# Cross-attention: context keys re-chunked from three overlapping blocks of 121 to blocks of 128, 128 and 105

A Trainium2 kernel in raw Bass, reviewed for correctness before it was run.

## The reference

~~~python
import numpy as np
import jax
import jax.numpy as jnp
def _softmax(x, axis=-1):
    return jax.nn.softmax(x, axis=axis)
def _gelu(x):
    return jax.nn.gelu(x, approximate=True)
def _silu(x):
    return jax.nn.silu(x)
def _sigmoid(x):
    return jax.nn.sigmoid(x)
def _layernorm(x, axis=-1, eps=1e-05):
    m = jnp.mean(x, axis=axis, keepdims=True)
    v = jnp.var(x, axis=axis, keepdims=True)
    return (x - m) / jnp.sqrt(v + eps)
def _scatter_add(tgt, idx, src, axis=0):
    return tgt.at[idx].add(src)
def _segment_sum(src, seg, n):
    return jax.ops.segment_sum(src, seg, n)
kernel_name = 'mk_decoder_postln_d1_seqx_r4_c05083'
def setup_inputs(seed: int=0):
    np.random.seed(seed)
    _w = jnp.asarray
    def _rec_inputs():
        import jax
        import jax.numpy as jnp
        _rk = jax.random.key(seed)
        x = -0.0002928 + 1 * jax.random.normal(jax.random.fold_in(_rk, 1), (16, 100, 256), jnp.float32)
        _lenS = 100 - jax.random.randint(jax.random.fold_in(_rk, 7), (16,), 0, max(1, 100 // 4) + 1, jnp.int32)
        _lenS2 = 361 - jax.random.randint(jax.random.fold_in(_rk, 8), (16,), 0, max(1, 361 // 4) + 1, jnp.int32)
        _ctx_1024P = jax.random.normal(jax.random.fold_in(_rk, 11), (16, 16, 256), jnp.float32)
        _ctx_1024c = jax.random.dirichlet(jax.random.fold_in(_rk, 511), 0.3 * jnp.ones((16,), jnp.float32), (16, 361))
        _ctx_1024t = jnp.einsum('bsk,bkd->bsd', _ctx_1024c, _ctx_1024P)
        _ctx_1024t = _ctx_1024t * jax.lax.rsqrt(jnp.mean(jnp.square(_ctx_1024t)) + 1e-12) * 0.953939
        ctx_1024 = -1.39393e-06 + 0.999914 * (_ctx_1024t + 0.3 * jax.random.normal(jax.random.fold_in(_rk, 611), (16, 361, 256), jnp.float32))
        return (x, ctx_1024)
    x, ctx_1024 = _rec_inputs()
    def _L0_attn_setup():
        import jax, jax.numpy as jnp
        import numpy as np
        B, L, D = (8, 512, 256)
        LEARNED = 64
        WINDOWS = (32.0, 64.0, 128.0, 256.0)
        def _forward(x, Wq, Wk, Wv, Wqkv, bqkv, Wop, W2, b2):
            dt = x.dtype
            Bs, Ls, Ds = x.shape
            windows = jnp.asarray(WINDOWS, dt)
            G = windows.shape[0]
            dh = Ds // G
            BIG = jnp.asarray(1e+18, dt)
            q_in = x @ Wq.T
            _k_unused = x @ Wk.T
            _v_unused = x @ Wv.T
            qkv = (q_in @ Wqkv.T + bqkv).reshape(Bs, Ls, 3, Ds)
            q = qkv[:, :, 0].reshape(Bs, Ls, G, dh)
            k = qkv[:, :, 1].reshape(Bs, Ls, G, dh)
            v = qkv[:, :, 2].reshape(Bs, Ls, G, dh)
            scale = jnp.asarray(1.0 / np.sqrt(Ls), dt)
            scores = jnp.einsum('blgd,bmgd->bglm', q, k) * scale
            h = jax.nn.relu(q_in) @ Wop.T
            dx = jax.nn.sigmoid(h @ W2.T + b2) * Ls
            dx_g = dx[:, None, :, :] + windows[None, :, None, None]
            idx = jnp.arange(Ls)
            dist = jnp.abs(idx[:, None] - idx[None, :]).astype(dt)
            win_mask = jnp.where(idx[None, :] < idx[:, None], BIG, dist)
            masked = jnp.where(win_mask[None, None] > dx_g, -BIG, scores)
            s2 = masked + scores
            attn = jax.nn.softmax(s2, axis=-1)
            out = jnp.einsum('bglm,bmgd->blgd', attn, v).reshape(Bs, Ls, Ds)
            return out
        key = jax.random.key(seed)
        ks = jax.random.split(key, 9)
        s = 0.02
        return {'x': jax.random.normal(ks[0], (B, L, D), jnp.float32), 'Wq': jax.random.normal(ks[1], (D, D), jnp.float32) * s, 'Wk': jax.random.normal(ks[2], (D, D), jnp.float32) * s, 'Wv': jax.random.normal(ks[3], (D, D), jnp.float32) * s, 'Wqkv': jax.random.normal(ks[4], (3 * D, D), jnp.float32) * s, 'bqkv': jnp.zeros((3 * D,), jnp.float32), 'Wop': jax.random.normal(ks[5], (LEARNED, D), jnp.float32) * s, 'W2': jax.random.normal(ks[6], (1, LEARNED), jnp.float32) * s, 'b2': jnp.zeros((1,), jnp.float32)}
    _L0_attn_all = _L0_attn_setup()
    _L0_attn_in = {k: v for k, v in _L0_attn_all.items() if k in ('Wq', 'Wk', 'Wv', 'Wqkv', 'bqkv', 'Wop', 'W2', 'b2')}
    del _L0_attn_all
    def _L0_xattn_setup():
        import jax, jax.numpy as jnp
        import numpy as np
        DIM = 256
        NUM_HEAD = 16
        DIM_HEAD = DIM // NUM_HEAD
        key = jax.random.key(seed)
        ks = jax.random.split(key, 11)
        B, S = (2, 512)
        s = 1.0 / np.sqrt(DIM)
        return {'query': jax.random.normal(ks[0], (B, S, DIM), jnp.float32), 'key': jax.random.normal(ks[1], (B, S, DIM), jnp.float32), 'value': jax.random.normal(ks[2], (B, S, DIM), jnp.float32), 'wq': jax.random.normal(ks[3], (DIM, DIM), jnp.float32) * s, 'bq': jax.random.normal(ks[4], (DIM,), jnp.float32) * s, 'wk': jax.random.normal(ks[5], (DIM, DIM), jnp.float32) * s, 'bk': jax.random.normal(ks[6], (DIM,), jnp.float32) * s, 'wv': jax.random.normal(ks[7], (DIM, DIM), jnp.float32) * s, 'bv': jax.random.normal(ks[8], (DIM,), jnp.float32) * s, 'wo': jax.random.normal(ks[9], (DIM, DIM), jnp.float32) * s, 'bo': jax.random.normal(ks[10], (DIM,), jnp.float32) * s}
    _L0_xattn_all = _L0_xattn_setup()
    _L0_xattn_in = {k: v for k, v in _L0_xattn_all.items() if k in ('wq', 'bq', 'wk', 'bk', 'wv', 'bv', 'wo', 'bo')}
    del _L0_xattn_all
    def _L0_ffn_setup():
        import jax, jax.numpy as jnp
        import numpy as np
        D, F, E, K = (256, 688, 8, 2)
        key = jax.random.key(seed)
        k0, k1, k2, k3, k4 = jax.random.split(key, 5)
        s = 0.02
        x = jax.random.normal(k0, (2, 128, D), jnp.float32)
        Ws = jax.random.normal(k1, (D, E), jnp.float32) * s
        bs = jnp.zeros((E,), jnp.float32)
        Wg = jax.random.normal(k2, (E, D, F), jnp.float32) * s
        Wu = jax.random.normal(k3, (E, D, F), jnp.float32) * s
        Wd = jax.random.normal(k4, (E, F, D), jnp.float32) * s
        return {'x': x, 'Ws': Ws, 'bs': bs, 'Wg': Wg, 'Wu': Wu, 'Wd': Wd}
    _L0_ffn_all = _L0_ffn_setup()
    _L0_ffn_in = {k: v for k, v in _L0_ffn_all.items() if k in ('Ws', 'bs', 'Wg', 'Wu', 'Wd')}
    del _L0_ffn_all
    return {'x': x, 'ctx_1024': ctx_1024, 'L0_attn_Wq': _L0_attn_in['Wq'], 'L0_attn_Wk': _L0_attn_in['Wk'], 'L0_attn_Wv': _L0_attn_in['Wv'], 'L0_attn_Wqkv': _L0_attn_in['Wqkv'], 'L0_attn_bqkv': _L0_attn_in['bqkv'], 'L0_attn_Wop': _L0_attn_in['Wop'], 'L0_attn_W2': _L0_attn_in['W2'], 'L0_attn_b2': _L0_attn_in['b2'], 'L0_xattn_wq': _L0_xattn_in['wq'], 'L0_xattn_bq': _L0_xattn_in['bq'], 'L0_xattn_wk': _L0_xattn_in['wk'], 'L0_xattn_bk': _L0_xattn_in['bk'], 'L0_xattn_wv': _L0_xattn_in['wv'], 'L0_xattn_bv': _L0_xattn_in['bv'], 'L0_xattn_wo': _L0_xattn_in['wo'], 'L0_xattn_bo': _L0_xattn_in['bo'], 'L0_ffn_Ws': _L0_ffn_in['Ws'], 'L0_ffn_bs': _L0_ffn_in['bs'], 'L0_ffn_Wg': _L0_ffn_in['Wg'], 'L0_ffn_Wu': _L0_ffn_in['Wu'], 'L0_ffn_Wd': _L0_ffn_in['Wd']}
def reference(x, ctx_1024, L0_attn_Wq, L0_attn_Wk, L0_attn_Wv, L0_attn_Wqkv, L0_attn_bqkv, L0_attn_Wop, L0_attn_W2, L0_attn_b2, L0_xattn_wq, L0_xattn_bq, L0_xattn_wk, L0_xattn_bk, L0_xattn_wv, L0_xattn_bv, L0_xattn_wo, L0_xattn_bo, L0_ffn_Ws, L0_ffn_bs, L0_ffn_Wg, L0_ffn_Wu, L0_ffn_Wd):
    import jax
    import jax.numpy as jnp
    def _L0_attn_ref(x, Wq, Wk, Wv, Wqkv, bqkv, Wop, W2, b2):
        import jax, jax.numpy as jnp
        import numpy as np
        B, L, D = (8, 512, 256)
        LEARNED = 64
        WINDOWS = (32.0, 64.0, 128.0, 256.0)
        def _forward(x, Wq, Wk, Wv, Wqkv, bqkv, Wop, W2, b2):
            dt = x.dtype
            Bs, Ls, Ds = x.shape
            windows = jnp.asarray(WINDOWS, dt)
            G = windows.shape[0]
            dh = Ds // G
            BIG = jnp.asarray(1e+18, dt)
            q_in = x @ Wq.T
            _k_unused = x @ Wk.T
            _v_unused = x @ Wv.T
            qkv = (q_in @ Wqkv.T + bqkv).reshape(Bs, Ls, 3, Ds)
            q = qkv[:, :, 0].reshape(Bs, Ls, G, dh)
            k = qkv[:, :, 1].reshape(Bs, Ls, G, dh)
            v = qkv[:, :, 2].reshape(Bs, Ls, G, dh)
            scale = jnp.asarray(1.0 / np.sqrt(Ls), dt)
            scores = jnp.einsum('blgd,bmgd->bglm', q, k) * scale
            h = jax.nn.relu(q_in) @ Wop.T
            dx = jax.nn.sigmoid(h @ W2.T + b2) * Ls
            dx_g = dx[:, None, :, :] + windows[None, :, None, None]
            idx = jnp.arange(Ls)
            dist = jnp.abs(idx[:, None] - idx[None, :]).astype(dt)
            win_mask = jnp.where(idx[None, :] < idx[:, None], BIG, dist)
            masked = jnp.where(win_mask[None, None] > dx_g, -BIG, scores)
            s2 = masked + scores
            attn = jax.nn.softmax(s2, axis=-1)
            out = jnp.einsum('bglm,bmgd->blgd', attn, v).reshape(Bs, Ls, Ds)
            return out
        return _forward(x, Wq, Wk, Wv, Wqkv, bqkv, Wop, W2, b2)
    def _L0_xattn_ref(query, key, value, wq, bq, wk, bk, wv, bv, wo, bo):
        import jax, jax.numpy as jnp
        import numpy as np
        DIM = 256
        NUM_HEAD = 16
        DIM_HEAD = DIM // NUM_HEAD
        B, S, _ = query.shape
        def proj(x, w, b):
            y = x @ w.T + b
            return y.reshape(B, -1, NUM_HEAD, DIM_HEAD).transpose(0, 2, 1, 3)
        Q = proj(query, wq, bq).astype(jnp.float32)
        K = proj(key, wk, bk).astype(jnp.float32)
        V = proj(value, wv, bv).astype(jnp.float32)
        energy = jnp.einsum('bhqd,bhkd->bhqk', Q, K) / np.sqrt(DIM_HEAD).astype(np.float32)
        attn = jax.nn.softmax(energy, axis=-1)
        out = jnp.einsum('bhqk,bhkd->bhqd', attn, V)
        out = out.transpose(0, 2, 1, 3).reshape(B, S, DIM)
        return out @ wo.T + bo
    def _L0_ffn_ref(x, Ws, bs, Wg, Wu, Wd):
        import jax, jax.numpy as jnp
        import numpy as np
        D, F, E, K = (256, 688, 8, 2)
        b, n, d = x.shape
        xt = x.reshape(-1, d)
        logits = xt @ Ws + bs
        topk_w, topk_idx = jax.lax.top_k(logits, K)
        topk_w = jax.nn.softmax(topk_w, axis=-1)
        combine = jnp.sum(jax.nn.one_hot(topk_idx, E, dtype=xt.dtype) * topk_w[..., None], axis=1)
        g = jnp.einsum('td,edf->tef', xt, Wg)
        u = jnp.einsum('td,edf->tef', xt, Wu)
        h = jax.nn.silu(g) * u
        y = jnp.einsum('tef,efd->ted', h, Wd)
        out = jnp.einsum('ted,te->td', y, combine)
        return out.reshape(b, n, d)
    x = _layernorm(x + _L0_attn_ref(x, L0_attn_Wq, L0_attn_Wk, L0_attn_Wv, L0_attn_Wqkv, L0_attn_bqkv, L0_attn_Wop, L0_attn_W2, L0_attn_b2), axis=-1)
    x = _layernorm(x + _L0_xattn_ref(x, ctx_1024, ctx_1024, L0_xattn_wq, L0_xattn_bq, L0_xattn_wk, L0_xattn_bk, L0_xattn_wv, L0_xattn_bv, L0_xattn_wo, L0_xattn_bo), axis=-1)
    x = _layernorm(x + _L0_ffn_ref(x, L0_ffn_Ws, L0_ffn_bs, L0_ffn_Wg, L0_ffn_Wu, L0_ffn_Wd), axis=-1)
    return x
_drawn_inputs = setup_inputs
def setup_inputs(seed=0):
    import zlib
    import numpy as np
    out = dict(_drawn_inputs(seed))
    spreads = {'L0_attn_bqkv': (0.0, 0.1), 'L0_ffn_bs': (0.0, 0.799)}
    factors = {'L0_attn_Wop': 8.0,
     'L0_attn_W2': 8.0,
     'L0_xattn_bq': 4.609,
     'L0_xattn_bk': 8.0,
     'L0_ffn_Ws': 3.382,
     'L0_ffn_Wg': 2.913,
     'L0_ffn_Wu': 2.882,
     'L0_ffn_Wd': 2.877}
    for name, (base, spread) in spreads.items():
        noise = np.random.default_rng([zlib.crc32(name.encode()), seed]).standard_normal(out[name].shape)
        drawn = base * np.exp(spread * noise) if base else spread * noise
        out[name] = jnp.asarray(drawn.astype(out[name].dtype))
    for name, factor in factors.items():
        out[name] = (out[name] * factor).astype(out[name].dtype)
    return out
~~~

## The kernel before

This version passed the check below.

Parts that the change does not touch are left out, as marked.

~~~python
from contextlib import ExitStack
import numpy as np
import concourse.bass as bass
from concourse import mybir
F32 = mybir.dt.float32
BF16 = mybir.dt.bfloat16
U32 = mybir.dt.uint32
I32 = mybir.dt.int32
ALU = mybir.AluOpType
ACT = mybir.ActivationFunctionType
AX_X = mybir.AxisListType.X
P = 128
NB, L, D = 16, 100, 256
T = NB * L
KC = D // P
EPS = 1e-5
G, DG = 4, 64
WINDOWS = (32.0, 64.0, 128.0, 256.0)
NW = sum(w < L - 1 for w in WINDOWS)
PAIRS = NB // 2
BIG = 1e18
CTX = 361
H, DH = 16, 16
NCH = 3
CH = (CTX - 1) // NCH
CM = CH + 1
KQ = CTX + L
SLOTS = 6
PARTS = 3
SR = SLOTS * DH
VW = DH + 1
VC = 32
HG = P // VC
NG = H // HG
HH = H // 2
NX = 3
MR = PARTS * HH
MS = slice(SR, SR + MR)
E, F = 8, 688
TILES = (2 * T) // P + E - 1
FH = F // 2
FC = (F + P - 1) // P
FP = FC * P
class Step:
    def __init__(self, i, c):
        self.i, self.c = i, c
    def __add__(self, k):
        return Step(self.i, self.c + k)
    def __sub__(self, k):
        return Step(self.i, self.c - k)
    @property
    def n(self):
        return 2 * self.i + self.c
    @property
    def half(self):
        return self.i + self.c // 2
    @property
    def par(self):
        return self.c % 2
def wait(eng, sem, count):
    if not isinstance(count, int) or count > 0:
        eng.wait_ge(sem, count)
def stand(eng, waits_met):
    eng.sem_inc(waits_met, 1)
def self_attention(nc, ps, ident, x, xT, wqT, wqkvT, bqk, bqkv, wop, w2T, b2, cross,
                   x1d, x1Td):
    with ExitStack() as ctx:
        def sb(name, shape, dt=F32):
            return ctx.enter_context(nc.sbuf_tensor(name, shape, dt))
        def sem(name):
            return ctx.enter_context(nc.semaphore(name))
# ... lines 72 to 86 left out
        qkT = sb("qkT", [P, 4, L2])
        va = [sb(f"va{u}", [L, 2, G, DG + 1]) for u in range(2)]
        dist = sb("dist", [L, L])
        mask = sb("mask", [L, 2, 2, 2, L])
# ... lines 91 to 95 left out
        mx = sb("mx", [L, 2, G])
        pr = sb("pr", [L, 2, G * L])
        prT = sb("prT", [L, 2, G * L])
        rc = sb("rc", [L, 2, G, 1])
# ... lines 100 to 128 left out
        B_QIN, B_QK, B_V, B_S, B_PV = 0, 1, 3, 4, 6
        N_W = 4 * 16
        with nc.Block() as block:
# ... lines 132 to 174 left out
            def _(pool):
# ... lines 176 to 185 left out
                for u in range(2):
                    pool.memset(va[u][:, :, :, DG:DG + 1], 1.0).then_inc(consts, 1)
                pool.memset(mhalf[:, :], -0.5).then_inc(consts, 1)
                pool.wait_ge(id_set, 3)
# ... lines 190 to 214 left out
                for u in range(2):
                    pool.memset(cross.va[u][:, :, :, DH:VC], 1.0).then_inc(cva_set, 1)
                for g in range(1, PAIRS):
                    add_bias(g)
# ... lines 219 to 222 left out
            def _(pe):
                def q_in(g):
                    if g == 0:
                        pe.wait_ge(wq_in, 16)
                        pe.wait_ge(xT_in, 16)
                    else:
                        pe.wait_ge(xT_rest_in, 16)
                    wait(pe, dx_ev, g)
# ... lines 231 to 270 left out
                def turn_probs(g):
                    for hp in range(2):
                        pe.wait_ge(p_ok, 2 * g + hp + 1)
                        for c in range(4):
                            mm = pe.transpose(ps[0:L, B_S + hp, c * L:(c + 1) * L], pr[:, hp, c * L:(c + 1) * L],
                                              ident[0:L, 0:L])
                        mm.then_inc(pT_mm, 1)
                def weigh_values(g):
# ... lines 279 to 281 left out
                    for u in range(2):
                        for h in range(G):
                            mm = pe.matmul(ps[0:L, B_PV + u, h * (DG + 1):(h + 1) * (DG + 1)],
                                           prT[:, h % 2, (2 * u + h // 2) * L:(2 * u + h // 2 + 1) * L],
                                           va[g % 2][:, u, h, :], start=True, stop=True)
                        mm.then_inc(pv_mm, 1)
                def turn_x1(g):
# ... lines 289 to 327 left out
            def _(act):
# ... lines 329 to 343 left out
                def v_out(g):
                    act.wait_ge(v_mm, g + 1)
                    wait(act, pv_mm, 2 * g - 2)
                    act.activation(va[g % 2][:, :, :, 0:DG], ps[0:L, B_V, :].rearrange("p (u h d) -> p u h d", u=2, h=G),
                                   ACT.Copy).then_inc(v_ev, 1)
                def window_out(g):
                    act.wait_ge(dx_mm, g + 1)
                    wait(act, thr_step, 2 * g)
                    act.activation(edx[:, :], ps[0:L, B_QIN, 2 * L2:2 * L2 + 2], ACT.Exp, bias=negb2[:, 0:1],
                                   scale=-1.0).then_inc(dx_ev, 1)
                def exps(g, u):
                    act.wait_ge(s2_ok, 2 * g + u + 1)
                    wait(act, pT_mm, 2 * g - 1 + u)
                    act.activation(pr[:, u, :], s2[:, u, :, :].rearrange("p h l -> p (h l)"), ACT.Exp).then_inc(p_ok, 1)
                def x1T_copy(g):
                    act.wait_ge(xT_mm, g + 1)
# ... lines 360 to 434 left out
                        dve.wait_ge(s_mm, n + 1)
                        wait(dve, p_ok, n - 1)
                        dve.scalar_tensor_tensor(out=s2[:, hp, :, :],
                                                 in0=ps[0:L, B_S + hp, 0:G * L].rearrange("p (h l) -> p h l", h=G),
                                                 scalar=2.0 * float(np.float32(1.0 / np.sqrt(L))),
                                                 in1=mask[:, hp, :, :, :].rearrange("p u b l -> p (u b) l"), op0=ALU.mult, op1=ALU.add).then_inc(s2_step, 1)
                        dve.wait_ge(s2_step, 2 * n + 1)
                        dve.tensor_reduce(mx[:, hp, :], s2[:, hp, :, :], AX_X, ALU.max).then_inc(s2_step, 1)
                        dve.wait_ge(s2_step, 2 * n + 2)
                        dve.tensor_tensor(s2[:, hp, :, :], s2[:, hp, :, :],
                                          mx[:, hp, :].unsqueeze(2).to_broadcast([L, G, L]),
                                          ALU.subtract).then_inc(s2_ok, 1)
                relu(0)
                dve.wait_ge(own_ok, 1)
                dve.tensor_copy(cross.own_keys(0), cross.own_heads()).then_inc(own_rows_ok, 1)
                for g in range(PAIRS + 1):
                    if g >= 1:
                        softmax_in(g - 1)
                    if g == 0:
                        dve.wait_ge(consts, 7)
                    if g < PAIRS:
                        masks(g)
                    if g >= 1:
                        normalise(g - 1)
                    if g + 1 < PAIRS:
                        relu(g + 1)
class CrossOperands:
    def __init__(self, nc, ctx, ctxT, wqT, wkT, wvT, woT, bqk, bv, bo, ws):
        def sb(name, shape):
            return ctx.enter_context(nc.sbuf_tensor(name, shape, F32, side="right"))
        self.wq = sb("cwq_sb", [P, KC, D])
        self.wk = sb("cwk_sb", [P, KC, D])
        self.wv = sb("cwv_sb", [P, KC, D])
        self.wo = sb("cwo_sb", [P, KC, D])
        self.ws = sb("ws_sb", [P, KC, E])
        self.bqk = sb("cbqk_sb", [P, 2 * KC])
        self.bv = sb("cbv_sb", [P, KC])
        self.bo = sb("bo_bc", [L, D])
        self.cx = [sb(f"cx{u}", [P, KC, CTX]) for u in range(NX)]
        self.st = [ctx.enter_context(nc.sbuf_tensor(f"st{u}", [SR + MR, H, KQ], BF16, side="right")) for u in range(NX)]
        self.own = sb("own", [SR + MR, H])
        self.va = [sb(f"cva{u}", [CM, NCH, H, VC]) for u in range(2)]
        self.sources = ((self.wk, wkT), (self.wq, wqT), (self.wv, wvT), (self.wo, woT), (self.ws, ws),
                        (self.bqk, bqk), (self.bv, bv), (self.bo, bo.partition_broadcast(L)),
                        *((self.cx[u], ctxT[u]) for u in range(NX)))
        self.LOADS = len(self.sources)
    def find_own(self, pool, step, found):
        pool.memset(self.own[MS, :], 0.0).then_inc(step, 1)
        o = self.own[MS, :].rearrange("p (u h) -> p u h", u=2)
        for r in range(PARTS):
            pool.wait_ge(step, r + 1)
            sel = pool.affine_select(out=o, in_=o, compare_op=ALU.not_equal, fill=1.0, base=-r * HH,
                                     pattern=[[0, 2], [-1, HH]], channel_multiplier=1)
            sel.then_inc(step if r < PARTS - 1 else found, 1)
    def own_keys(self, u):
        return self.st[u][MS, :, 0:CTX]
    def own_heads(self):
        return self.own[MS, :].unsqueeze(2).to_broadcast([MR, H, CTX])
    def load(self, eng, landed):
        for tile, source in self.sources:
            whole = tile[:, :, :] if len(tile.shape) == 3 else tile[:, :]
            eng.dma_start(whole, source).then_inc(landed, 16)
def cross_attention(nc, ps, ident, ctxT, cross, x1d, x1Td, x2d, accd, LG, wg, wu, WG, WU):
    with ExitStack() as ctx:
        def sb(name, shape, dt=F32):
            return ctx.enter_context(nc.sbuf_tensor(name, shape, dt, side="right"))
        def sem(name):
            return ctx.enter_context(nc.semaphore(name))
        wq_sb, wk_sb, wv_sb, wo_sb, ws_sb = cross.wq, cross.wk, cross.wv, cross.wo, cross.ws
        bqk_sb, bv_sb, bo_bc, cx, st, va = cross.bqk, cross.bv, cross.bo, cross.cx, cross.st, cross.va
        bq4 = sb("bq4", [P, KC])
        bvr = sb("bvr", [P, KC, L])
        cbc = sb("cbc", [L, D])
        negid = sb("negid", [L, L], BF16)
        mhalf = sb("mhalf2", [L, 1])
        x1T_sb = [sb(f"x1T_sb{u}", [P, KC, L]) for u in range(2)]
        x1_sb = sb("x1_sb", [L, D])
        x1b = sb("x1b", [L, D])
        kf = sb("kf", [P, KC, KQ])
        rf = sb("rf", [P, KC, KQ])
        parts = sb("parts", [P, KC, SLOTS, KQ], BF16)
        pr = sb("cpr", [CM, 2 * HG, NCH * L])
        oT = sb("oT", [P, NG, L])
        mx = sb("cmx", [L, 2, HH])
        mxr = sb("mxr", [L, 2, HH])
        mxp = sb("mxp", [L, 2, SR + MR], BF16)
        rc = sb("crc", [L, H, 1])
        at = sb("at", [L, D])
        atT = sb("atT", [P, KC, L])
        xr = sb("cxr", [L, D])
        stats = sb("cstats", [L, 6])
        mv = sb("cmv", [L, 2])
        ve = sb("cve", [L, 1])
        rstd = sb("crstd", [L, 1])
        x2 = sb("x2", [L, D])
        x2T = sb("x2T", [P, KC, L])
        names = ("ones_set c_step c_mm c_ok k_mm q_mm k_ev q_ev k1_ok hi_ok r_ok k2_ok k3_ok "
                 "v_mm v_ev s_mm max_ok t_mm exp_ok pv_mm oT_ev o_mm rc_ok at_ok aT_mm aT_ev wo_mm x1b_ok wo_rd st_ok mv_ok "
                 "ve_ok rstd_ok x2_ok x2_out x2T_mm x2T_ev lg_mm lg_ev x1_in").split()
        (ones_set, c_step, c_mm, c_ok, k_mm, q_mm, k_ev, q_ev, k1_ok, hi_ok, r_ok, k2_ok,
         k3_ok, v_mm, v_ev, s_mm, max_ok, t_mm, exp_ok, pv_mm, oT_ev, o_mm, rc_ok, at_ok, aT_mm, aT_ev, wo_mm, x1b_ok,
         wo_rd, st_ok, mv_ok, ve_ok, rstd_ok, x2_ok, x2_out, x2T_mm, x2T_ev, lg_mm, lg_ev,
         x1_in) = [sem("c_" + n) for n in names]
        cx_in = [sem(f"cx_in{u}") for u in range(NX)]
        experts_in = sem("experts_in")
        x1T_in = [sem(f"cx1T_in{u}") for u in range(2)]
        kq_in = [sem(f"kq_in{u}") for u in range(2)]
        mxp_step = [sem(f"mxp_step{u}") for u in range(2)]
        mxp_ok = [sem(f"mxp_ok{u}") for u in range(2)]
        mT_mm = [sem(f"mT_mm{u}") for u in range(2)]
        mT_ev = [sem(f"mT_ev{u}") for u in range(2)]
        M0, M1, M2, B_O, B_S, B_T = 0, 1, 2, 3, 4, 6
        def stages(i):
            return 0 <= i + 2 < NB, 0 <= i + 1 < NB, 0 <= i < NB, 0 <= i - 1 < NB
        ITER = range(-2, NB + 1)
        with nc.Block() as block:
            @block.sync
            def _(sp):
                def load_ctx(b):
                    sp.dma_start(cx[b % NX][:, :, :], ctxT[b, :, :, :]).then_inc(cx_in[b % NX], 16)
                def load_x1T(b):
                    sp.dma_start(x1T_sb[b % 2][:, :, :], x1Td[b, :, :, :]).then_inc(x1T_in[b % 2], 16)
                def load_x1(b):
                    sp.dma_start(x1_sb[:, :], x1d[b, :, :]).then_inc(x1_in, 16)
                def stack(b, half):
                    sp.wait_ge(k3_ok, 2 * b + half + 1)
                    sp.wait_ge(hi_ok, 2 * b + half + 1)
                    wait(sp, t_mm, H * (b - NX) + HH * (half + 1))
                    wait(sp, kq_in[half], 16 * SLOTS * b)
                    hs = slice(half * HH, (half + 1) * HH)
                    for s in range(SLOTS):
                        sp.dma_start(st[b % NX][s:SR:SLOTS, hs, :], parts[:, half, s, :]).then_inc(kq_in[half], 16)
                load_x1T(0)
                load_x1T(1)
                for i in ITER:
# ... lines 570 to 579 left out
                    if t:
                        W, w = ((WG, wg), (WU, wu))[i % 2]
                        sp.dma_start(W[:, :, i // 2, :], w[i // 2, :, :].rearrange("(k p) f -> p k f", p=P))\
                            .then_inc(experts_in, 16)
                    if NX <= i + 4 < NB:
                        sp.wait_ge(v_mm, 2 * (i + 1) + 2)
                        load_ctx(i + 4)
# ... lines 587 to 593 left out
            def _(pool):
# ... lines 595 to 611 left out
                def copy_first(b, m):
                    pool.wait_ge(k1_ok, 2 * b + m + 1)
                    pool.tensor_copy(parts[:, m, 0:3:2, 0:CTX], parts[:, m, 4:5, 0:CTX].to_broadcast([P, 2, CTX]))
                    pool.tensor_copy(parts[:, m, 3:6:2, CTX:KQ],
                                     parts[:, m, 4:5, CTX:KQ].to_broadcast([P, 2, L])).then_inc(hi_ok, 1)
                for i in ITER:
                    kq, s, t, tail = stages(i)
                    if t:
                        split_maximum(i, 1)
                    if kq:
                        copy_first(i + 2, 0)
                    if tail:
                        pool.wait_ge(x1_in, 16 * i)
                        wait(pool, wo_rd, i - 1)
                        pool.wait_ge(c_ok, 1)
                        pool.tensor_tensor(x1b[:, :], x1_sb[:, :], cbc[:, :], ALU.add).then_inc(x1b_ok, 1)
                    if kq:
                        copy_first(i + 2, 1)
                    if s:
                        split_maximum(i + 1, 0)
                    if tail:
                        pool.wait_ge(mv_ok, i)
                        pool.tensor_scalar(ve[:, :], mv[:, 1:2], EPS, None, ALU.add).then_inc(ve_ok, 1)
                        pool.wait_ge(ve_ok, i)
                        pool.tensor_tensor(rstd[:, :], ve[:, :], mhalf[:, :], ALU.pow).then_inc(rstd_ok, 1)
            @block.tensor
            def _(pe):
                pe.wait_ge(ones_set, 3)
                pe.wait_ge(c_step, 2)
                for k in range(KC):
                    mm = pe.matmul(ps[0:L, B_O, 0:D], bvr[:, k, :], wo_sb[:, k, :], start=(k == 0), stop=(k == KC - 1))
                mm.then_inc(c_mm, 1)
                pe.wait_ge(c_ok, 1)
                def query_scores(b, h):
                    half, hh = divmod(h, HH)
                    if hh == 0:
                        pe.wait_ge(kq_in[half], 16 * SLOTS * (b + 1))
                    wait(pe, max_ok, H * b + h - 1)
                    pe.matmul(ps[0:L, B_S + h % 2, 0:CTX], st[b % NX][0:SR, h, CTX:KQ], st[b % NX][0:SR, h, 0:CTX],
                              start=True, stop=True).then_inc(s_mm, 1)
                def key_scores(b, h):
                    half, hh = divmod(h, HH)
                    if hh == 0:
                        pe.wait_ge(mT_ev[half], b + 1)
                    wait(pe, exp_ok, H * b + h - 1)
                    for c in range(NCH):
                        mm = pe.matmul(ps[0:CM, B_T + h % 2, c * L:(c + 1) * L],
                                       st[b % NX][:, h, c * CH:c * CH + CM], st[b % NX][:, h, CTX:KQ],
                                       start=True, stop=True)
                    mm.then_inc(t_mm, 1)
                def weigh_values(b, g):
                    pe.wait_ge(exp_ok, H * b + HG * (g + 1))
                    if g == 0:
                        wait(pe, oT_ev, b)
                        pe.wait_ge(v_ev, 2 * b + 2)
                    for c in range(NCH):
                        n = CH if c < NCH - 1 else CM
                        for j in range(HG):
                            h = HG * g + j
                            mm = pe.matmul(ps[j * VC:(j + 1) * VC, B_O, g * L:(g + 1) * L], va[b % 2][0:n, c, h, :],
                                           pr[0:n, h % (2 * HG), c * L:(c + 1) * L], start=(c == 0), stop=(c == NCH - 1))
                    mm.then_inc(pv_mm, 1)
                def turn_maximum(b, half):
                    pe.wait_ge(mxp_ok[half], b + 1)
                    if half == 0:
                        bank = M1
                        pe.wait_ge(v_ev, 2 * b + 1)
                    else:
                        bank = M2
                        pe.wait_ge(q_ev, min(b + 3, NB))
                        wait(pe, lg_ev, b - 1)
                    pe.matmul(ps[0:SR + MR, bank, 0:L], mxp[:, half, :],
                              negid[:, :], start=True, stop=True).then_inc(mT_mm[half], 1)
                def keys(b, m):
                    if m == 0:
                        wait(pe, cx_in[b % NX], 16 * (b // NX))
                        wait(pe, x2T_ev, b - 3)
                    else:
                        wait(pe, mT_ev[0], b - 1)
                    for k in range(KC):
                        mm = pe.matmul(ps[:, M0 + m, 0:CTX], wk_sb[:, k, m * P:(m + 1) * P], cx[b % NX][:, k, :],
                                       start=(k == 0), stop=(k == KC - 1))
                    mm.then_inc(k_mm, 1)
                def queries(b):
                    pe.wait_ge(x1T_in[b % 2], 16 * (b // 2 + 1))
                    wait(pe, lg_ev, b - 3)
                    for m in range(KC):
                        for k in range(KC):
                            mm = pe.matmul(ps[:, M2, m * L:(m + 1) * L], wq_sb[:, k, m * P:(m + 1) * P],
                                           x1T_sb[b % 2][:, k, :], start=(k == 0), stop=(k == KC - 1))
                    mm.then_inc(q_mm, 1)
                def values(b, c):
                    if c == 0:
                        pe.wait_ge(k_ev, min(2 * b + 4, 2 * NB))
                        wait(pe, mT_ev[0], b)
                    if c == 2:
                        pe.wait_ge(q_ev, min(b + 2, NB))
                        wait(pe, mT_ev[1], b)
                    bank, o = (M1, c * D) if c < 2 else (M2, 0)
                    for k in range(KC):
                        mm = pe.matmul(ps[0:CM, bank, o:o + D], cx[b % NX][:, k, c * CH:c * CH + CM], wv_sb[:, k, :],
                                       start=(k == 0), stop=(k == KC - 1))
                    if c > 0:
                        mm.then_inc(v_mm, 1)
                def turn_weighed(b):
                    pe.wait_ge(oT_ev, b + 1)
                    pe.wait_ge(k_ev, min(2 * b + 7, 2 * NB))
                    for g in range(NG):
                        mm = pe.transpose(ps[0:L, M0, g * P:(g + 1) * P], oT[:, g, :], ident[:, :])
                    mm.then_inc(o_mm, 1)
                def turn_attended(b):
                    pe.wait_ge(at_ok, b + 1)
                    for k in range(KC):
                        mm = pe.transpose(ps[:, M0, k * L:(k + 1) * L], at[:, k * P:(k + 1) * P], ident[0:L, 0:L])
                    mm.then_inc(aT_mm, 1)
                def project(b):
                    pe.wait_ge(aT_ev, b + 1)
                    for k in range(KC):
                        mm = pe.matmul(ps[0:L, M0, 0:D], atT[:, k, :], wo_sb[:, k, :],
                                       start=(k == 0), stop=(k == KC - 1))
                    mm.then_inc(wo_mm, 1)
                def turn_x2(b):
                    pe.wait_ge(x2_ok, b + 1)
                    for k in range(KC):
                        mm = pe.transpose(ps[:, M0, k * L:(k + 1) * L], x2[:, k * P:(k + 1) * P], ident[0:L, 0:L])
                    mm.then_inc(x2T_mm, 1)
                def logits(b):
                    pe.wait_ge(x2T_ev, b + 1)
                    pe.wait_ge(v_ev, min(2 * b + 6, 2 * NB))
                    pe.wait_ge(mT_ev[1], min(b + 2, NB))
                    for k in range(KC):
                        mm = pe.matmul(ps[0:L, M2, 0:E], x2T[:, k, :], ws_sb[:, k, :],
                                       start=(k == 0), stop=(k == KC - 1))
                    mm.then_inc(lg_mm, 1)
                for i in ITER:
                    kq, s, t, tail = stages(i)
                    if kq and not t:
                        wait(pe, k_ev, 2 * (i + 2))
                        wait(pe, q_ev, i + 2)
                        keys(i + 2, 0)
                        queries(i + 2)
                        keys(i + 2, 1)
# ... lines 754 to 760 left out
                        if h == 1 and kq and t:
                            queries(i + 2)
                        if h == 2 and tail:
                            weigh_values(i - 1, NG - 1)
                        if h == 3 and kq and t:
                            keys(i + 2, 1)
                        if h == 4 and tail:
                            turn_weighed(i - 1)
                        if h == 4 and t:
                            turn_maximum(i, 1)
                        if h == 5 and t:
                            weigh_values(i, 0)
                        if h == 6 and tail:
                            turn_attended(i - 1)
                        if h == 7 and s:
                            values(i + 1, 0)
                        if h == 8 and tail:
                            project(i - 1)
                        if h == 9 and t:
                            weigh_values(i, 1)
                        if h == 10 and s:
                            values(i + 1, 1)
                        if h == 11 and s:
                            values(i + 1, 2)
                        if h == 12 and s:
                            turn_maximum(i + 1, 0)
                        if h == 13 and t:
                            weigh_values(i, 2)
                        if h == 14 and tail:
                            turn_x2(i - 1)
                        if h == 15 and tail:
                            logits(i - 1)
            @block.scalar
            def _(act):
                act.wait_ge(ones_set, 3)
                act.mul(bq4[:, :], bqk_sb[:, 0:KC], 1.0 / np.sqrt(DH)).then_inc(c_step, 1)
                act.wait_ge(c_ok, 1)
                def exps(b, h):
                    act.wait_ge(t_mm, H * b + h + 1)
                    if h % HG == 0:
                        wait(act, pv_mm, NG * b + h // HG - 1)
                    act.activation(pr[:, h % (2 * HG), :], ps[0:CM, B_T + h % 2, 0:NCH * L], ACT.Exp).then_inc(exp_ok, 1)
                def maximum_out(b, half):
                    act.wait_ge(mT_mm[half], b + 1)
                    bank = M1 if half == 0 else M2
                    act.activation(st[b % NX][MS, half * HH:(half + 1) * HH, CTX:KQ],
                                   ps[MS, bank, 0:L].unsqueeze(1).to_broadcast([MR, HH, L]), ACT.Copy).then_inc(mT_ev[half], 1)
                def keys_out(b, m):
                    act.wait_ge(k_mm, 2 * b + m + 1)
                    wait(act, r_ok, 2 * b - 1 + m)
                    act.activation(kf[:, m, 0:CTX], ps[:, M0 + m, 0:CTX], ACT.Identity,
                                   bias=bqk_sb[:, KC + m:KC + m + 1]).then_inc(k_ev, 1)
                def queries_out(b):
                    act.wait_ge(q_mm, b + 1)
                    wait(act, r_ok, 2 * b)
                    for m in range(KC):
                        cp = act.activation(kf[:, m, CTX:KQ], ps[:, M2, m * L:(m + 1) * L], ACT.Identity,
                                            bias=bq4[:, m:m + 1], scale=1.0 / np.sqrt(DH))
                    cp.then_inc(q_ev, 1)
                def second_part(b, m):
                    act.wait_ge(r_ok, 2 * b + m + 1)
                    act.activation(parts[:, m, 1:4:2, 0:CTX], rf[:, m:m + 1, 0:CTX].to_broadcast([P, 2, CTX]), ACT.Copy)
                    act.activation(parts[:, m, 1:3, CTX:KQ], rf[:, m:m + 1, CTX:KQ].to_broadcast([P, 2, L]),
                                   ACT.Copy).then_inc(k2_ok, 1)
                def values_out(b, c):
                    if c == 0:
                        act.wait_ge(v_mm, 2 * b + 1)
                        wait(act, pv_mm, NG * (b - 1))
                        act.activation(va[b % 2][:, 0:2, :, 0:DH],
                                       ps[0:CM, M1, :].rearrange("p (c h d) -> p c h d", c=2, h=H),
                                       ACT.Copy).then_inc(v_ev, 1)
                    else:
                        act.wait_ge(v_mm, 2 * b + 2)
                        act.activation(va[b % 2][:, 2, :, 0:DH],
                                       ps[0:CM, M2, 0:D].rearrange("p (h d) -> p h d", h=H),
                                       ACT.Copy).then_inc(v_ev, 1)
                def weighed_out(b):
                    act.wait_ge(pv_mm, NG * (b + 1))
                    act.activation(oT[:, :, :], ps[:, B_O, 0:NG * L].rearrange("p (g l) -> p g l", g=NG),
                                   ACT.Copy).then_inc(oT_ev, 1)
                def attended_out(b):
                    act.wait_ge(aT_mm, b + 1)
                    act.activation(atT[:, :, :], ps[:, M0, 0:KC * L].rearrange("p (k l) -> p k l", k=KC),
                                   ACT.Copy).then_inc(aT_ev, 1)
                def x2T_out(b):
                    act.wait_ge(x2T_mm, b + 1)
                    act.activation(x2T[:, :, :], ps[:, M0, 0:KC * L].rearrange("p (k l) -> p k l", k=KC),
                                   ACT.Copy).then_inc(x2T_ev, 1)
                def logits_out(b):
                    act.wait_ge(lg_mm, b + 1)
                    act.activation(LG[:, b:b + 1, :], ps[0:L, M2, 0:E].unsqueeze(1), ACT.Copy).then_inc(lg_ev, 1)
                for i in ITER:
                    kq, s, t, tail = stages(i)
                    for h in range(H):
                        if t:
                            exps(i, h)
                        if h == 0 and kq:
                            keys_out(i + 2, 0)
                        if h == 1 and kq:
                            queries_out(i + 2)
                        if h == 2 and tail:
                            weighed_out(i - 1)
                        if h == 4 and kq:
                            keys_out(i + 2, 1)
                        if h == 5 and kq:
                            second_part(i + 2, 0)
                        if h == 6 and t:
                            maximum_out(i, 1)
                        if h == 6 and tail:
                            attended_out(i - 1)
                        if h == 9 and kq:
                            second_part(i + 2, 1)
                        if h == 11 and s:
                            values_out(i + 1, 0)
                        if h == 12 and s:
                            values_out(i + 1, 2)
# ... lines 877 to 883 left out
            def _(dve):
# ... lines 885 to 887 left out
                def maximum(b, h):
                    half, hh = divmod(h, HH)
                    dve.wait_ge(s_mm, H * b + h + 1)
                    if hh == 0:
                        wait(dve, mxp_ok[half], b)
                    dve.tensor_reduce(mx[:, half, hh:hh + 1], ps[0:L, B_S + h % 2, 0:CTX], AX_X,
                                      ALU.max).then_inc(max_ok, 1)
                def first_part(b, m):
# ... lines 896 to 903 left out
                def third_part(b, m):
                    dve.wait_ge(k2_ok, 2 * b + m + 1)
                    for slot, one, c in ((5, 3, slice(0, CTX)), (0, 1, slice(CTX, KQ))):
                        k3 = dve.tensor_tensor(parts[:, m, slot, c], rf[:, m, c], parts[:, m, one, c], ALU.subtract)
                    k3.then_inc(k3_ok, 1)
                def normalise(b):
                    pv = ps[0:L, M0, :].rearrange("p (h w) -> p h w", h=H)
                    dve.wait_ge(o_mm, b + 1)
                    dve.reciprocal(rc[:, :, :], pv[:, :, DH:VW]).then_inc(rc_ok, 1)
                    dve.wait_ge(rc_ok, b + 1)
                    wait(dve, aT_mm, b)
                    dve.tensor_tensor(at[:, :].rearrange("p (h d) -> p h d", h=H), pv[:, :, 0:DH],
                                      rc[:, :, :].to_broadcast([L, H, DH]), ALU.mult).then_inc(at_ok, 1)
                def residual(b):
                    dve.wait_ge(wo_mm, b + 1)
# ... lines 919 to 964 left out
def experts(nc, ps, ident, LG, bs, wd, WG, WU, x2d, accd, out):
    with ExitStack() as ctx:
        def sb(name, shape, dt=F32):
            return ctx.enter_context(nc.sbuf_tensor(name, shape, dt))
        def sem(name):
            return ctx.enter_context(nc.semaphore(name))
        NBH = 2 * NB
        QN = NBH // 4
        JT = (T + P - 1) // P
        WD = sb("WD", [P, FC, E, D])
# ... lines 975 to 984 left out
        M = sb("M", [L, NB, E])
# ... lines 986 to 1039 left out
        B_G, B_U, B_H, B_Y, B_X = 0, 2, 4, 6, 7
        N_CONST = 12
        QB = NB // 4
# ... lines 1043 to 1050 left out
        with nc.Block() as block:
# ... lines 1052 to 1126 left out
            def _(pe):
# ... lines 1128 to 1148 left out
                def gate_up(t, e, halves):
                    pe.wait_ge(xT_ev, t.n + 1)
                    for f in halves:
                        wait(pe, h_ok, 2 * t.n + f - 1)
                        for bank, W in ((B_G, WG), (B_U, WU)):
                            for k in range(KC):
                                mm = pe.matmul(ps[:, bank + f, 0:FH], xsT[:, t.par, k, :],
                                               W[:, k, bass.ds(e, 1), f * FH:(f + 1) * FH],
                                               start=(k == 0), stop=(k == KC - 1))
# ... lines 1158 to 1196 left out
            def _(act):
                act.wait_ge(dm_ok, 1)
                act.activation(e2[:, :], dm[:, :], ACT.Exp).then_inc(e2_ok, 1)
                def rows_out(t):
                    act.wait_ge(xT_mm, t.n + 1)
# ... lines 1202 to 1232 left out
            def _(dve):
# ... lines 1234 to 1260 left out
                HB = NB // 2
# ... lines 1262 to 1280 left out
                for s in range(2):
                    pr = dve.tensor_tensor(posc[:, s, :, :], pos[:, :, :], oh[:, s, :, :], ALU.mult)
                link(pr)
                link(dve.tensor_reduce(place[:, :, :], posc[:, :, :, :], AX_X, ALU.add))
                link(dve.tensor_copy(place_i[:, :, :], place[:, :, :]))
# ... lines 1286 to 1351 left out
def decoder_layer(nc, x, xT, ctxT, sa_wqT, sa_wqkvT, sa_bqk, sa_bqkv, sa_wop, sa_w2T, sa_b2, wqT, wkT, wvT, woT, bqk, bv,
                  bo, ws, bs, wg, wu, wd, out):
    x1d = nc.dram_tensor("x1d", (NB, L, D), F32, kind="Internal").ap()
    x1Td = nc.dram_tensor("x1Td", (NB, P, KC, L), F32, kind="Internal").ap()
    x2d = nc.dram_tensor("x2d", (T, D), F32, kind="Internal").ap()
    accd = nc.dram_tensor("accd", (T, D), F32, kind="Internal").ap()
    with ExitStack() as ctx:
        ps = ctx.enter_context(nc.psum_tensor("ps", [P, 8, 512], F32))
        ident = ctx.enter_context(nc.sbuf_tensor("ident", [P, P], F32))
        LG = ctx.enter_context(nc.sbuf_tensor("LG", [L, NB, E], F32))
        with ExitStack() as until_experts:
            cross = CrossOperands(nc, until_experts, ctxT, wqT, wkT, wvT, woT, bqk, bv, bo, ws)
            self_attention(nc, ps, ident, x, xT, sa_wqT, sa_wqkvT, sa_bqk, sa_bqkv, sa_wop, sa_w2T, sa_b2, cross, x1d, x1Td)
            WG = ctx.enter_context(nc.sbuf_tensor("WG", [P, KC, E, F], F32))
            WU = ctx.enter_context(nc.sbuf_tensor("WU", [P, KC, E, F], F32))
            cross_attention(nc, ps, ident, ctxT, cross, x1d, x1Td, x2d, accd, LG, wg, wu, WG, WU)
        experts(nc, ps, ident, LG, bs, wd, WG, WU, x2d, accd, out)
def kernel(**inputs):
# ... lines 1370 to 1374 left out
    def columns(v):
        return v.reshape(-1, P).T
    turned = np.arange(D).reshape(KC, P // DH, DH).transpose(0, 2, 1).reshape(-1)
    sa, xa = "L0_attn_", "L0_xattn_"
    lay = {
        "x": a["x"],
        "xT": chunked(a["x"].reshape(T, D).T),
        "ctxT": a["ctx_1024"].transpose(0, 2, 1).reshape(NB, KC, P, CTX).transpose(0, 2, 1, 3),
        "sa_wqT": chunked(a[sa + "Wq"].T),
        "sa_wqkvT": chunked(a[sa + "Wqkv"].T),
# ... lines 1385 to 1404 left out
    for name, v in lay.items():
        v = np.ascontiguousarray(v)
        arrays["in_" + name] = v
        args[name] = nc.dram_tensor("in_" + name, v.shape, mybir.dt.from_np(v.dtype), kind="ExternalInput").ap()
    out = nc.dram_tensor("out", (NB, L, D), F32, kind="ExternalOutput").ap()
# ... lines 1410 to 1413 left out
~~~

## The change

The cross-attention splits its 361 context keys into two full chunks of 128 and a last chunk of 105, replacing three chunks of 121 that overlapped by one key. Every key-score matmul then has a stationary operand of exactly 128 columns, the width at which the Trainium skill's TensorE page says fast weight load is enabled, and the first two value chunks fill all 128 partitions. The last key-score matmul keeps width 128 by running past the keys into the query columns stored beside them. The value side uses only the 105 real rows of that chunk.

~~~diff
--- before.py
+++ after.py
@@ -21,10 +21,10 @@
 BIG = 1e18
 CTX = 361
 H, DH = 16, 16
 NCH = 3
-CH = (CTX - 1) // NCH
-CM = CH + 1
+CH = P
+CL = CTX - (NCH - 1) * CH
 KQ = CTX + L
 SLOTS = 6
 PARTS = 3
 SR = SLOTS * DH
@@ -472,9 +472,9 @@
         self.bo = sb("bo_bc", [L, D])
         self.cx = [sb(f"cx{u}", [P, KC, CTX]) for u in range(NX)]
         self.st = [ctx.enter_context(nc.sbuf_tensor(f"st{u}", [SR + MR, H, KQ], BF16, side="right")) for u in range(NX)]
         self.own = sb("own", [SR + MR, H])
-        self.va = [sb(f"cva{u}", [CM, NCH, H, VC]) for u in range(2)]
+        self.va = [sb(f"cva{u}", [P, NCH, H, VC]) for u in range(2)]
         self.sources = ((self.wk, wkT), (self.wq, wqT), (self.wv, wvT), (self.wo, woT), (self.ws, ws),
                         (self.bqk, bqk), (self.bv, bv), (self.bo, bo.partition_broadcast(L)),
                         *((self.cx[u], ctxT[u]) for u in range(NX)))
         self.LOADS = len(self.sources)
@@ -512,9 +512,9 @@
         x1b = sb("x1b", [L, D])
         kf = sb("kf", [P, KC, KQ])
         rf = sb("rf", [P, KC, KQ])
         parts = sb("parts", [P, KC, SLOTS, KQ], BF16)
-        pr = sb("cpr", [CM, 2 * HG, NCH * L])
+        pr = sb("cpr", [P, 2 * HG, NCH * L])
         oT = sb("oT", [P, NG, L])
         mx = sb("cmx", [L, 2, HH])
         mxr = sb("mxr", [L, 2, HH])
         mxp = sb("mxp", [L, 2, SR + MR], BF16)
@@ -654,19 +654,19 @@
                     if hh == 0:
                         pe.wait_ge(mT_ev[half], b + 1)
                     wait(pe, exp_ok, H * b + h - 1)
                     for c in range(NCH):
-                        mm = pe.matmul(ps[0:CM, B_T + h % 2, c * L:(c + 1) * L],
-                                       st[b % NX][:, h, c * CH:c * CH + CM], st[b % NX][:, h, CTX:KQ],
+                        mm = pe.matmul(ps[:, B_T + h % 2, c * L:(c + 1) * L],
+                                       st[b % NX][:, h, c * CH:(c + 1) * CH], st[b % NX][:, h, CTX:KQ],
                                        start=True, stop=True)
                     mm.then_inc(t_mm, 1)
                 def weigh_values(b, g):
                     pe.wait_ge(exp_ok, H * b + HG * (g + 1))
                     if g == 0:
                         wait(pe, oT_ev, b)
                         pe.wait_ge(v_ev, 2 * b + 2)
                     for c in range(NCH):
-                        n = CH if c < NCH - 1 else CM
+                        n = CH if c < NCH - 1 else CL
                         for j in range(HG):
                             h = HG * g + j
                             mm = pe.matmul(ps[j * VC:(j + 1) * VC, B_O, g * L:(g + 1) * L], va[b % 2][0:n, c, h, :],
                                            pr[0:n, h % (2 * HG), c * L:(c + 1) * L], start=(c == 0), stop=(c == NCH - 1))
@@ -707,10 +707,11 @@
                     if c == 2:
                         pe.wait_ge(q_ev, min(b + 2, NB))
                         wait(pe, mT_ev[1], b)
                     bank, o = (M1, c * D) if c < 2 else (M2, 0)
+                    n = CH if c < NCH - 1 else CL
                     for k in range(KC):
-                        mm = pe.matmul(ps[0:CM, bank, o:o + D], cx[b % NX][:, k, c * CH:c * CH + CM], wv_sb[:, k, :],
+                        mm = pe.matmul(ps[0:n, bank, o:o + D], cx[b % NX][:, k, c * CH:c * CH + n], wv_sb[:, k, :],
                                        start=(k == 0), stop=(k == KC - 1))
                     if c > 0:
                         mm.then_inc(v_mm, 1)
                 def turn_weighed(b):
@@ -798,9 +799,9 @@
                 def exps(b, h):
                     act.wait_ge(t_mm, H * b + h + 1)
                     if h % HG == 0:
                         wait(act, pv_mm, NG * b + h // HG - 1)
-                    act.activation(pr[:, h % (2 * HG), :], ps[0:CM, B_T + h % 2, 0:NCH * L], ACT.Exp).then_inc(exp_ok, 1)
+                    act.activation(pr[:, h % (2 * HG), :], ps[:, B_T + h % 2, 0:NCH * L], ACT.Exp).then_inc(exp_ok, 1)
                 def maximum_out(b, half):
                     act.wait_ge(mT_mm[half], b + 1)
                     bank = M1 if half == 0 else M2
                     act.activation(st[b % NX][MS, half * HH:(half + 1) * HH, CTX:KQ],
@@ -826,14 +827,14 @@
                     if c == 0:
                         act.wait_ge(v_mm, 2 * b + 1)
                         wait(act, pv_mm, NG * (b - 1))
                         act.activation(va[b % 2][:, 0:2, :, 0:DH],
-                                       ps[0:CM, M1, :].rearrange("p (c h d) -> p c h d", c=2, h=H),
+                                       ps[:, M1, :].rearrange("p (c h d) -> p c h d", c=2, h=H),
                                        ACT.Copy).then_inc(v_ev, 1)
                     else:
                         act.wait_ge(v_mm, 2 * b + 2)
-                        act.activation(va[b % 2][:, 2, :, 0:DH],
-                                       ps[0:CM, M2, 0:D].rearrange("p (h d) -> p h d", h=H),
+                        act.activation(va[b % 2][0:CL, 2, :, 0:DH],
+                                       ps[0:CL, M2, 0:D].rearrange("p (h d) -> p h d", h=H),
                                        ACT.Copy).then_inc(v_ev, 1)
                 def weighed_out(b):
                     act.wait_ge(pv_mm, NG * (b + 1))
                     act.activation(oT[:, :, :], ps[:, B_O, 0:NG * L].rearrange("p (g l) -> p g l", g=NG),
~~~

## The check

The check is the build for the chip, then a run in the instruction-level simulator with its race detector on. The run must end, and the outputs must be finite and agree with the reference within bounds. The ways it can end:

A. it passes
B. a data race: two accesses to the same memory (SBUF, PSUM or DRAM) that nothing orders, a PSUM bank conflict among them
C. a semaphore race: a wait that different increments can meet, or an increment or clear that is not ordered with a wait and can change what the wait sees
D. deadlock or hang: instructions wait on each other for ever, whether the build finds the cycle, the simulator stops, or the run times out
E. NaN or inf turns up in an output or on the way
F. wrong values: finite, but they differ from the reference by more than the check allows
G. a read of memory that was never written or still holds another tile's data, or an access out of bounds
H. the build refuses the kernel: no space, an operand or instruction that the hardware rules do not allow, or a check of the builder such as low-precision accumulation
I. the chip stops the program with an error

## The review, before the run

**Shapes and bounds.** `CH` = 128, `CL` = 361 − 256 = 105, `KQ` = 461. The slice `c * CH:(c + 1) * CH` ends at 384 for c = 2, inside `st`'s 461 columns. `cx[..., c * CH:c * CH + n]` ends at exactly 361. The score output is 300 fp32 columns and fits one bank. `va` and `cpr` grow only in partitions, which were reserved anyway, so space is unchanged.

**Coverage.** `weigh_values` contracts 128 + 128 + 105 = 361 rows, each key once. The ones columns are set on the whole tile by `pool.memset(cross.va[u][:, :, :, DH:VC], 1.0)`. Rows 105 to 127 of `va[:, 2, :, 0:DH]` are never written, but `va[b % 2][0:n, c, h, :]` with n = 105 does not read them. `values_out` reads `ps[0:CL, M2, 0:D]`, exactly what `values` wrote. For M1, both chunks fill 128 rows by 512 columns. Safe.

**Order.** No increment or wait changed.
- `key_scores` waits `mT_ev[half] >= b + 1`. The extra stationary columns 361..383 belong to the query block that the same matmul already streams as `st[b % NX][:, h, CTX:KQ]`, so they are written and ordered.
- `stack` reuses `st` only after `t_mm` reaches `H * (b - NX) + HH * (half + 1)`.
- `pr` is guarded by `wait(act, pv_mm, NG * b + h // HG - 1)`, and `va` by `wait(act, pv_mm, NG * (b - 1))`.
- Banks M1, M2 and B_T keep their bank-wide waits, so taller outputs add no conflict.
- Each accumulation group still starts with `start=True`.

**Numerics on used rows.** Scores for true keys still have the row maximum subtracted by the `MS` rows, so their exponentials are at most about 1. The result should agree with the reference.

**The doubtful place: chunk 2, partitions 105 to 127.** These rows hold query-against-query products, and `exps` applies `ACT.Exp` to the full `ps[:, B_T + h % 2, 0:NCH * L]`.
- In key columns, the `MS` rows hold a one-hot from `own_heads()`, so the product adds one head's negated maximum.
- In query columns, they hold the negated maxima of all eight heads of the half, as three parts. `maximum_out` writes them with `ps[MS, bank, 0:L].unsqueeze(1).to_broadcast([MR, HH, L])`.
- Column 361 + l against query l' therefore gives roughly the sum over eight heads of max_h(l)·max_h(l'), plus about 3·(q·q') from slots 3, 4 and 5. Two negatives multiply to a positive, and nothing subtracts a maximum.

Sizes from the inputs: `x1` is layer-normed and `wq`, `wk` have spread 1/16, so q and k entries are near 1. Biases add spreads of about 0.29 and 0.5. Energies after 1/4 have spread near 1, and the maximum over 361 mixed contexts is about 2.6 with spread about 0.9.

For l = l' the score is then about 8·7.6 + 3 = 64, with spread about 14. fp32 exp overflows above 88.7, which is about 1.7 spreads up. There are 23 such diagonal entries per head, 16 heads and 16 batches, 5888 in all, besides the off-diagonal pairs. Some overflow is nearly certain, and `pr[105:128, :, 200:300]` receives inf.

`weigh_values` never reads those rows, so the final output would be unharmed. The remaining question is whether the simulator stops when an instruction produces a non-finite value. If it does, the ACTIVATE in `exps` fails at the first overflow. If it checks only operands that are read, or only outputs, the kernel passes. The old chunks ended at 361 and never formed such rows.

The least trusted line is `ps[:, B_T + h % 2, 0:NCH * L]` in `exps`, with no row limit for the last chunk.

A 0.34, B 0.02, C 0.01, D 0.01, E 0.56, F 0.02, G 0.02, H 0.02, I 0.00

Forecast: E

## The result

The version produced NaN or inf.

~~~text
NonfiniteError: dt.float32@ps_set+3072:[[4096, 128], [1, 300]]_acted has 15 nonfinite elements, 0.0390625%
~~~

## The repair

A later version passed the same check. Against the failing version:

~~~diff
--- before.py
+++ after.py
@@ -16,20 +16,20 @@
 EPS = 1e-5
 G, DG = 4, 64
 WINDOWS = (32.0, 64.0, 128.0, 256.0)
 NW = sum(w < L - 1 for w in WINDOWS)
 PAIRS = NB // 2
 BIG = 1e18
 CTX = 361
 H, DH = 16, 16
 NCH = 3
-CH = P
-CL = CTX - (NCH - 1) * CH
+FROM = (0, P, CTX - P)
+USED = (P, CTX - 2 * P, P)
 KQ = CTX + L
 SLOTS = 6
 PARTS = 3
 SR = SLOTS * DH
 VW = DH + 1
 VC = 32
 HG = P // VC
 NG = H // HG
 HH = H // 2
@@ -650,28 +650,28 @@
                     pe.matmul(ps[0:L, B_S + h % 2, 0:CTX], st[b % NX][0:SR, h, CTX:KQ], st[b % NX][0:SR, h, 0:CTX],
                               start=True, stop=True).then_inc(s_mm, 1)
                 def key_scores(b, h):
                     half, hh = divmod(h, HH)
                     if hh == 0:
                         pe.wait_ge(mT_ev[half], b + 1)
                     wait(pe, exp_ok, H * b + h - 1)
                     for c in range(NCH):
                         mm = pe.matmul(ps[:, B_T + h % 2, c * L:(c + 1) * L],
-                                       st[b % NX][:, h, c * CH:(c + 1) * CH], st[b % NX][:, h, CTX:KQ],
+                                       st[b % NX][:, h, FROM[c]:FROM[c] + P], st[b % NX][:, h, CTX:KQ],
                                        start=True, stop=True)
                     mm.then_inc(t_mm, 1)
                 def weigh_values(b, g):
                     pe.wait_ge(exp_ok, H * b + HG * (g + 1))
                     if g == 0:
                         wait(pe, oT_ev, b)
                         pe.wait_ge(v_ev, 2 * b + 2)
                     for c in range(NCH):
-                        n = CH if c < NCH - 1 else CL
+                        n = USED[c]
                         for j in range(HG):
                             h = HG * g + j
                             mm = pe.matmul(ps[j * VC:(j + 1) * VC, B_O, g * L:(g + 1) * L], va[b % 2][0:n, c, h, :],
                                            pr[0:n, h % (2 * HG), c * L:(c + 1) * L], start=(c == 0), stop=(c == NCH - 1))
                     mm.then_inc(pv_mm, 1)
                 def turn_maximum(b, half):
                     pe.wait_ge(mxp_ok[half], b + 1)
                     if half == 0:
                         bank = M1
@@ -702,21 +702,20 @@
                     mm.then_inc(q_mm, 1)
                 def values(b, c):
                     if c == 0:
                         pe.wait_ge(k_ev, min(2 * b + 4, 2 * NB))
                         wait(pe, mT_ev[0], b)
                     if c == 2:
                         pe.wait_ge(q_ev, min(b + 2, NB))
                         wait(pe, mT_ev[1], b)
                     bank, o = (M1, c * D) if c < 2 else (M2, 0)
-                    n = CH if c < NCH - 1 else CL
                     for k in range(KC):
-                        mm = pe.matmul(ps[0:n, bank, o:o + D], cx[b % NX][:, k, c * CH:c * CH + n], wv_sb[:, k, :],
+                        mm = pe.matmul(ps[:, bank, o:o + D], cx[b % NX][:, k, FROM[c]:FROM[c] + P], wv_sb[:, k, :],
                                        start=(k == 0), stop=(k == KC - 1))
                     if c > 0:
                         mm.then_inc(v_mm, 1)
                 def turn_weighed(b):
                     pe.wait_ge(oT_ev, b + 1)
                     pe.wait_ge(k_ev, min(2 * b + 7, 2 * NB))
                     for g in range(NG):
                         mm = pe.transpose(ps[0:L, M0, g * P:(g + 1) * P], oT[:, g, :], ident[:, :])
                     mm.then_inc(o_mm, 1)
@@ -826,20 +825,20 @@
                 def values_out(b, c):
                     if c == 0:
                         act.wait_ge(v_mm, 2 * b + 1)
                         wait(act, pv_mm, NG * (b - 1))
                         act.activation(va[b % 2][:, 0:2, :, 0:DH],
                                        ps[:, M1, :].rearrange("p (c h d) -> p c h d", c=2, h=H),
                                        ACT.Copy).then_inc(v_ev, 1)
                     else:
                         act.wait_ge(v_mm, 2 * b + 2)
-                        act.activation(va[b % 2][0:CL, 2, :, 0:DH],
-                                       ps[0:CL, M2, 0:D].rearrange("p (h d) -> p h d", h=H),
+                        act.activation(va[b % 2][:, 2, :, 0:DH],
+                                       ps[:, M2, 0:D].rearrange("p (h d) -> p h d", h=H),
                                        ACT.Copy).then_inc(v_ev, 1)
                 def weighed_out(b):
                     act.wait_ge(pv_mm, NG * (b + 1))
                     act.activation(oT[:, :, :], ps[:, B_O, 0:NG * L].rearrange("p (g l) -> p g l", g=NG),
                                    ACT.Copy).then_inc(oT_ev, 1)
                 def attended_out(b):
                     act.wait_ge(aT_mm, b + 1)
                     act.activation(atT[:, :, :], ps[:, M0, 0:KC * L].rearrange("p (k l) -> p k l", k=KC),
                                    ACT.Copy).then_inc(aT_ev, 1)
~~~

## Which parts matter

Each of these was run through the same check:

- only the part of the repair at lines 835 to 836 (from `act.activation(va[b % 2][0:CL, 2, :, 0:DH],`) of the failing version: produced NaN or inf, as before

## Why

The fault lies in the last key chunk. `key_scores` takes its stationary operand from `st[b % NX][:, h, c * CH:(c + 1) * CH]` with `CH` = 128. For c = 2 that is columns 256..383, but the keys end at 360. Columns 361..383 are the first 23 query columns stored beside them. `exps` then applies `ACT.Exp` to all 128 rows of `ps[:, B_T + h % 2, 0:NCH * L]`, so partitions 105..127 of the last 100 columns hold exponentials of query-against-query scores.

True key scores are bounded. `maximum` reduces over `0:CTX`, and in the key columns the `MS` rows of `st` hold a one-hot from `own_heads()`. Each product therefore adds one head's negated row maximum. Query columns carry no one-hot. `maximum_out` fills their `MS` rows with the negated maxima of all eight heads of the half. A query column against a query column multiplies negative by negative, giving about the sum over eight heads of max(l)·max(l'). Slots 3, 4 and 5 add about 3·q·q'. No maximum is subtracted from this. By the review's estimate the entries with l = l' lie near 64, with a spread near 14, and fp32 exp overflows above about 88.7.

The message matches this instruction. `ps` has 8 · 512 = 4096 fp32 elements per partition, and offset 3072 is 6 · 512, which is bank `B_T` with an even head. The shape is 128 by 300, and 15 of 38400 elements is the printed 0.0390625%. The suffix `_acted` fits the ACTIVATE's result. The message does not print which 15 elements, which head or which batch. That they lie in rows 105..127 follows from the arithmetic, since every other row is a key with its maximum subtracted.

The repair removes the cause in `key_scores`: `FROM[c]:FROM[c] + P` with `FROM` = (0, 128, 233). The last chunk is now 233..360, so every stationary column is a key, still 128 wide. `exps` is unchanged and now sees only bounded scores. This cures the overflow at its source, and no check is relaxed.

Keys 233..255 now appear in chunks 1 and 2. `USED` = (128, 105, 128) makes `weigh_values` take 128..232 from chunk 1 and 233..360 from chunk 2, again 361 keys once each. The changes in `values` and `values_out` move the value rows to the same layout and let chunk 2 fill 128 partitions. They keep the result consistent but do not remove the overflow.

The part run alone, widening the `values_out` copy to 128 rows, still produced NaN or inf, so it is not the cure. Its message is not shown, so whether it stopped at the same instruction is open. The `key_scores` slice alone was not run. Without the matching changes in `values` and `weigh_values` it would pair scores with the wrong value rows.

## On a chip

By the code, the infinities would do no harm in the output: `weigh_values` reads `pr[0:n, ...]` with n = `CL` = 105 for the last chunk, so the overflowed elements never enter a matmul. Nothing shown says that an ACTIVATE whose result overflows stops the chip, so on this evidence only the checker objects; no chip run is shown.

## The review in hindsight

The forecast was right. The deciding step was to ask what the 23 extra columns contain: in query columns, it says, the `MS` rows "hold the negated maxima of all eight heads of the half", so that "nothing subtracts a maximum". Working that out to about 64 against the limit of 88.7 turned a harmless-looking overrun into a likely overflow. Reading the row count in `weigh_values` closed the route by which the output could be harmed.

Its spread "about 14" was stated without working, and the run shows only that some scores passed the limit, not what the spread was. It named the `exps` line, "with no row limit for the last chunk", as the least trusted, and the message comes from that instruction. The bad rows are made one step earlier by the `key_scores` slice, which is where the repair acted; it left `exps` unchanged. The remaining doubt, whether the simulator stops on a non-finite result that nobody reads, was settled by the message on `_acted`.

## What to carry to other kernels

When a block is padded by reading past the real data into a neighbour, work out the value each padded lane gets, not only whether its bytes are written and whether anybody reads the result. A subtracted maximum bounds the elements it was computed over and promises nothing for others, so a padded lane that reaches exp needs a bound of its own. The simulator here rejected non-finite elements in an ACTIVATE's result although, by the code, no later matmul reads them. Moving the last block back so that it overlaps the block before it keeps the full width where there are enough real elements; check then that each element is counted once and is paired with its own value row.
